# A change to a kernel

A Trainium2 kernel in raw Bass. Each change is traced through the code before it is run; then its result is given, and at the end why.

## The inputs

From the reference program:

~~~python
kernel_name = 'mk_metaformer_d1_conv_nchw512_r4_9ae4a3'
~~~

The reference program's inputs, by name, type and shape:

~~~text
x: float32 [16, 128, 48, 48]
L0_conv_norm_w: float32 [128]
L0_conv_norm_b: float32 [128]
L0_conv_fc1_w: float32 [128, 8]
L0_conv_fc1_b: float32 [8]
L0_conv_fc2_w: float32 [8, 128]
L0_conv_fc2_b: float32 [128]
L0_conv_Win: float32 [4, 32, 64]
L0_conv_conv_w: float32 [4, 32, 1, 3, 3]
L0_conv_conv_b: float32 [4, 32]
L0_conv_Wx: float32 [4, 10, 32]
L0_conv_Wdt: float32 [4, 32, 8]
L0_conv_dt_bias: float32 [4, 32]
L0_conv_A_log: float32 [4, 32, 1]
L0_conv_Dp: float32 [4, 32]
L0_conv_onorm_w: float32 [4, 32]
L0_conv_onorm_b: float32 [4, 32]
L0_conv_Wout: float32 [4, 32, 32]
L0_conv_proj_w: float32 [128, 128]
L0_conv_proj_b: float32 [128]
L0_conv_skip_scale: float32 [1]
L0_ffn_gate_weight: float32 [128, 16]
L0_ffn_w1: float32 [16, 128, 128]
L0_ffn_b1: float32 [16, 128]
L0_ffn_w2: float32 [16, 128, 128]
L0_ffn_b2: float32 [16, 128]
~~~

## The kernel

This version passes the check below. Parts that the changes do not touch are left out, as marked.

~~~python
from contextlib import ExitStack
import concourse.bass as bass
from concourse import mybir
ALU = mybir.AluOpType
ACT = mybir.ActivationFunctionType
AX_X = mybir.AxisListType.X
F32 = mybir.dt.float32
F32R = mybir.dt.float32r
U32 = mybir.dt.uint32
B, C, HH, WW = 16, 128, 48, 48
L = HH * WW
KD = 4
DC = C // KD
E, DFF = 16, 128
CAP = L // E * 2
R1 = C // 16
TH = 3
TL = L // TH
CH = TL // 2
CR = CH // WW
PW = WW + 2
PL = (HH + 2) * PW
SL = HH * PW
QL = L // 4
QH = QL // 2
NT = 6
TT = QL // NT
BG = 128 // E
SOFTPLUS_MAX = 40.0
MATS = ["J128", "CEN128", "CEN32", "J32", "IDENT", "WZ", "WXT", "WDTT", "WB", "WCC", "WOUT", "PROJ", "FC2"]
VECS = ["norm_w", "norm_b", "conv_b", "dt_bias", "A_log", "Dp", "onorm_w", "onorm_b", "proj_b", "fc1_b", "fc2_b",
        "skip", "eps_in", "eps_ln"]
def build_program(nc, x, mats, vecs, fc1, gate, winx, convw, w1, b1, w2, b2, out):
    x2_dram = nc.dram_tensor("x2_dram", (B, C, L), F32).ap()
    xf_parts = [nc.dram_tensor(f"xf_{n}", (B, C, L), F32).ap() for n in ("high", "low")]
    aff_dram = nc.dram_tensor("aff_dram", (B, E, L), F32).ap()
    gates_dram = nc.dram_tensor("gates_dram", (B, E, L), F32).ap()
    gate_parts = [nc.dram_tensor(f"gates_{n}", (B, E, L), F32).ap() for n in ("high", "low")]
    with ExitStack() as keep:
        def sb(name, shape, dt=F32):
            return keep.enter_context(nc.sbuf_tensor(name, shape, dt))
        psum = keep.enter_context(nc.psum_tensor("psum", [128, 8, 512], F32))
        route = Route(sb, keep.enter_context(nc.semaphore("search0")))
        mixer_phase(nc, psum, route, x, mats, vecs, fc1, gate, winx, convw, x2_dram, xf_parts, aff_dram, gates_dram, gate_parts)
        expert_phase(nc, psum, route, w1, w2, b1, b2, x2_dram, xf_parts, aff_dram, gates_dram, gate_parts, out)
def wait(eng, semaphore, value):
    if not isinstance(value, int) or value > 0:
        eng.wait_ge(semaphore, value)
def slot(psum, s):
    return psum[:, 2 * s:2 * s + 2, 0:CH]
def third(t):
    return slice(t * TL, (t + 1) * TL)
def halves(ap):
    return ap.rearrange("p (a n) -> p a n", a=2)
def done(b, t=TH - 1):
    return b * TH + (t + 1)
def in_order(k, image, c):
    if k % 2:
        image = image[:, ::-1, ::-1]
    if k >= 2:
        image = image.rearrange("p h w -> p w h")
    return image[:, c * CR:(c + 1) * CR, :]
class Route:
    BITS = 30
    STEP, INIT = 5, 2
    def __init__(self, sb, steps):
        self.steps = steps
        self.A = sb("affinities", [128, L])
        self.thr, self.cand, self.take, self.bit = (sb(n, [128, 1], U32) for n in ("thr", "cand", "take", "bit"))
        self.cnt = sb("cnt", [128, 1])
    def init(self, v, step):
        v.memset(self.thr[:], 0).then_inc(step, 1)
        v.memset(self.bit[:], 2 ** (self.BITS - 1)).then_inc(step, 1)
    def search(self, v, step, n, reached):
        base = n * self.STEP + self.INIT
        v.wait_ge(step, base)
        v.tensor_tensor(self.cand[:], self.thr[:], self.bit[:], ALU.bitwise_or).then_inc(step, 1)
        v.wait_ge(step, base + 1)
        v.tensor_scalar(reached, self.A[:], self.cand[:].bitcast(F32), 0.0, ALU.is_ge, ALU.add,
                        accum_out=self.cnt[:]).then_inc(step, 1)
        v.wait_ge(step, base + 2)
        v.tensor_scalar(self.take[:], self.cnt[:], float(CAP), self.bit[:], ALU.is_ge, ALU.mult).then_inc(step, 1)
        v.wait_ge(step, base + 3)
        v.tensor_tensor(self.thr[:], self.thr[:], self.take[:], ALU.bitwise_or).then_inc(step, 1)
        v.tensor_scalar(self.bit[:], self.bit[:], 1, None, ALU.logical_shift_right).then_inc(step, 1)
    def gates(self, v, step, stages, W, Q, gated):
        A, cnt, t = self.A[:], self.cnt[:], self.thr[:].bitcast(F32)
        n = self.INIT + self.BITS * self.STEP
        for stage in stages:
            if stage == 0:
                v.wait_ge(step, n)
                v.tensor_scalar(W, A, t, 0.0, ALU.is_gt, ALU.add, accum_out=cnt).then_inc(step, 1)
            elif stage == 1:
                v.wait_ge(step, n + 1)
                v.tensor_scalar(cnt, cnt, -1.0, float(CAP), ALU.mult, ALU.add).then_inc(step, 1)
                v.tensor_scalar(Q, A, t, None, ALU.is_equal).then_inc(step, 1)
            elif stage == 2:
                v.wait_ge(step, n + 3)
                v.tensor_tensor_scan(W, Q, Q, 0.0, ALU.add, ALU.max).then_inc(step, 1)
            elif stage == 3:
                v.wait_ge(step, n + 4)
                v.scalar_tensor_tensor(Q, W, cnt, Q, ALU.is_le, ALU.mult).then_inc(step, 1)
            elif stage == 4:
                v.wait_ge(step, n + 5)
                v.scalar_tensor_tensor(Q, A, t, Q, ALU.is_gt, ALU.add).then_inc(step, 1)
            elif stage == 5:
                v.wait_ge(step, n + 6)
# ... lines 108 to 111 left out
            else:
                v.wait_ge(step, n + 8)
                v.tensor_tensor(self.A[:].bitcast(F32R), W, Q, ALU.subtract).then_inc(gated, 1)
    def store_gates(self, sp, group, W, Q, gates_dram, gate_parts, stored):
        images = slice(group * BG, (group + 1) * BG)
        for dst, src in ((gates_dram, W), (gate_parts[0], Q), (gate_parts[1], self.A[:])):
            sp.dma_start(dst[images].rearrange("b e n -> (b e) n"), src).then_inc(stored, 16)
def mixer_phase(nc, psum, route, x, mats, vecs, fc1, gate, winx, convw, x2_dram, xf_parts, aff_dram, gates_dram,
                gate_parts):
    SEARCH_FROM = 10
    PER = route.BITS // (B - 1 - SEARCH_FROM)
    with ExitStack() as ctx:
        def sb(name, shape):
            return ctx.enter_context(nc.sbuf_tensor(name, shape, F32))
        def sem(name):
            return ctx.enter_context(nc.semaphore(name))
        m_all = sb("m_all", [128, len(MATS), 128])
        M = {n: m_all[:, i, :] for i, n in enumerate(MATS)}
        v_all = sb("v_all", [128, len(VECS)])
        V = {n: v_all[:, i:i + 1] for i, n in enumerate(VECS)}
# ... lines 132 to 141 left out
        X = [sb(f"X{i}", [128, L]) for i in range(2)]
        XS = [sb(f"XS{i}", [128, PL]) for i in range(2)]
        zsum = [sb(f"zsum{i}", [128, TH]) for i in range(2)]
        stack = sb("stack", [96, KD, SL])
        SQ = sb("SQ", [128, L])
        RS = sb("RS", [128, L])
        U = sb("U", [128, L])
        ZS = sb("ZS", [128, L])
        CLXM = sb("CLXM", [128, L])
        DH = sb("DH", [128, L])
        DA = sb("DA", [128, L])
        DU = sb("DU", [128, L])
        G = sb("G", [128, L])
        XF = G
        XF_HIGH, XF_LOW = (buf[:].bitcast(F32R) for buf in (ZS, DU))
        X2 = sb("X2", [128, L])
        se1 = sb("se1", [R1, 1])
        sex = sb("sex", [128, 1])
        s1 = sb("s1", [128, 3])
        LGT = sb("LGT", [128, QL])
# ... lines 162 to 164 left out
        names = ("consts a_loaded gates_ready gates_stored border_zero prep_exp prep_vec prep_mm prep_done x_loaded stacked x2_stored high_stored low_stored aff_stored "
# ... lines 166 to 168 left out
                 "yc_pe sq2 var2_pe ln2 rstd2 yn g "
                 "out_pe xm cen3_pe sq3 var3_pe ln3 rstd3 proj_pe pr x2 "
                 "cen4_pe sq4 var4_pe ln4 rstd4 xf xf_high xf_low "
                 "skipped dpu_pool dpu lg_pe lg_copy lgt_pe lg_max lg_sub lg_exp lg_sum lg_rec aff_ready afft_pe afft").split()
        S = {n: sem("m_" + n) for n in names}
        search = route.steps
        def run(eng, front, mid, tail, gate_of_last=None, begin_search=None):
            def pair(b0, searching, ends=False):
                for par in range(2):
                    b = b0 + par
                    last = ends and par == 1
                    mid(b, par, searching)
                    if not last:
                        front(b + 1, 1 - par)
                    tail(b, par, last, searching)
            front(0, 0)
            pair(0, False)
            if begin_search:
                with eng.Fori(1, SEARCH_FROM // 2) as i:
                    pair(i * 2, False)
                begin_search()
            with eng.Fori(SEARCH_FROM // 2 if begin_search else 1, B // 2 - 1) as i:
                pair(i * 2, True)
            pair(B - 2, True, ends=True)
            if gate_of_last:
                gate_of_last()
        def after_first(b):
            return not (isinstance(b, int) and b == 0)
        block = ctx.enter_context(nc.Block())
        @block.sync
        def _(sp):
            for dst, src in ((m_all[:], mats), (v_all[:], vecs), (fc1s[:], fc1), (gates[:, 0:E], gate),
                             (winxs[:], winx), (convws[:], convw)):
                sp.dma_start(dst, src).then_inc(S["consts"], 16)
            def load(b, par):
                sp.dma_start(X[par][:], x[b]).then_inc(S["x_loaded"], 16)
            def front(b, par):
                wait(sp, S["xs"], done(b))
                wait(sp, S["conv_pe"], b * TH)
                for j in range(3):
                    for k in range(KD):
                        sp.dma_start(stack[DC * j:DC * j + DC, k, :],
                                     XS[par][DC * k:DC * k + DC, j * PW:j * PW + SL]).then_inc(S["stacked"], 16)
            def mid(b, par, searching):
                if not (isinstance(b, int) and b == B - 1):
                    wait(sp, S["x2"], b * TH)
                    load(b + 1, 1 - par)
                if after_first(b):
                    store_affinities(b)
            def tail(b, par, last, searching):
                wait(sp, S["x2"], done(b))
                sp.dma_start(x2_dram[b], X2[:]).then_inc(S["x2_stored"], 16)
                wait(sp, S["xf_high"], done(b))
                sp.dma_start(xf_parts[0][b], ZS[:]).then_inc(S["high_stored"], 16)
                wait(sp, S["xf_low"], done(b))
                sp.dma_start(xf_parts[1][b], DU[:]).then_inc(S["low_stored"], 16)
            def store_affinities(b):
                wait(sp, S["afft"], b)
                for j in range(4):
                    sp.dma_start(aff_dram[b - 1, :, j * QL:(j + 1) * QL],
                                 LGT[32 * j:32 * j + E, :]).then_inc(S["aff_stored"], 16)
            def begin_search():
                wait(sp, S["aff_stored"], 64 * (SEARCH_FROM - 1))
                sp.dma_start(route.A[:], aff_dram[0:BG].rearrange("b e n -> (b e) n")).then_inc(S["a_loaded"], 16)
            load(0, 0)
            def gate_of_last():
                wait(sp, S["gates_ready"], 1)
                route.store_gates(sp, 0, XS[B % 2][:, 0:L], X[B % 2][:], gates_dram, gate_parts, S["gates_stored"])
                store_affinities(B)
            run(sp, front, mid, tail, gate_of_last, begin_search)
            for s in ("x2_stored", "high_stored", "low_stored"):
                wait(sp, S[s], 16 * B)
            wait(sp, S["aff_stored"], 64 * B)
            wait(sp, S["gates_stored"], 16 * 3)
        @block.gpsimd
        def _(pool):
            for i in range(2):
                nc.gpsimd.memset(XS[i][:], 0.0).then_inc(S["border_zero"], 1)
            nc.gpsimd.memset(aff[:], 0.0).then_inc(S["border_zero"], 1)
            nc.gpsimd.memset(gates[:, E:32], 0.0).then_inc(S["border_zero"], 1)
            def front(b, par):
                pass
            def mid(b, par, searching):
                wait(pool, S["low_stored"], b * 16)
                for t in range(TH):
                    wait(pool, S["delta"], done(b, t))
                    wait(pool, S["u"], done(b, t))
                    nc.gpsimd.tensor_tensor(DU[:, third(t)], DH[:, third(t)], U[:, third(t)],
                                            ALU.mult).then_inc(S["du_pool"], 1)
                for t in range(TH - 1):
                    wait(pool, S["hc"], done(b, t))
                    wait(pool, S["skipped"], b * (TH - 1) + (t + 1))
                    nc.gpsimd.tensor_tensor(DU[:, third(t)], DU[:, third(t)], CLXM[:, third(t)],
                                            ALU.add).then_inc(S["dpu_pool"], 1)
            def tail(b, par, last, searching):
                wait(pool, S["yc_pe"], done(b))
                for t in range(TH):
                    wait(pool, S["xf"], done(b, t))
                    wait(pool, S["xf_high"], done(b, t))
                    nc.gpsimd.tensor_tensor(XF_LOW[:, third(t)], XF[:, third(t)], ZS[:, third(t)],
                                            ALU.subtract).then_inc(S["xf_low"], 1)
            run(pool, front, mid, tail)
        @block.scalar
        def _(act):
            def rstd(ln, ps, b, t, out_sem, eps, scale=1.0):
                nc.scalar.activation(halves(RS[:, third(t)]), slot(psum, ps), ACT.Ln, bias=V[eps],
                                     scale=scale).then_inc(S[ln], 1)
                wait(act, S[ln], done(b, t))
                nc.scalar.activation(RS[:, third(t)], RS[:, third(t)], ACT.Exp, scale=-0.5).then_inc(S[out_sem], 1)
# ... lines 278 to 282 left out
            def norm(squares, rstds):
                squares(0)
                squares(1)
                rstds(0)
                squares(2)
                rstds(1)
                rstds(2)
            def front(b, par):
                def squares(t):
                    wait(act, S["cen1_pe"], done(b, t))
                    if after_first(b):
                        wait(act, S["var2_pe"], done(b - 1, t))
                    nc.scalar.activation(halves(SQ[:, third(t)]), slot(psum, 1 + t), ACT.Square).then_inc(S["sq1"], 1)
                def rstds(t):
                    wait(act, S["var1_pe"], done(b, t))
                    if after_first(b):
                        wait(act, S["yn"], done(b - 1, t))
                    rstd("ln1", 0, b, t, "rstd1", "eps_in", 1.0 + 1e-5)
# ... lines 301 to 306 left out
            def copy_logits(b):
                wait(act, S["lg_pe"], b)
                wait(act, S["aff_stored"], (b - 1) * 64)
                nc.scalar.activation(LGT[:].rearrange("p (a n) -> p a n", a=2), psum[:, 4:6, 0:QH],
                                     ACT.Copy).then_inc(S["lg_copy"], 1)
            def exp_logits(b):
                wait(act, S["lg_sub"], b)
                nc.scalar.activation(lg[:], lg[:], ACT.Exp).then_inc(S["lg_exp"], 1)
            def copy_affinities(b):
                wait(act, S["afft_pe"], b)
                nc.scalar.activation(LGT[:].rearrange("p (a n) -> p a n", a=2), psum[:, 4:6, 0:QH],
                                     ACT.Copy).then_inc(S["afft"], 1)
            def mid(b, par, searching):
# ... lines 320 to 338 left out
                def decay(t):
                    wait(act, S["delta"], done(b, t))
                    nc.scalar.activation(DA[:, third(t)], DH[:, third(t)], ACT.Exp, scale=a_neg).then_inc(S["decay"], 1)
                def skipped(t):
                    nc.scalar.activation(CLXM[:, third(t)], U[:, third(t)], ACT.Copy, scale=V["Dp"]).then_inc(S["skipped"], 1)
# ... lines 344 to 358 left out
                def squares(t):
                    if t == 1 and after_first(b):
                        copy_affinities(b)
                    wait(act, S["yc_pe"], done(b, t))
                    nc.scalar.activation(halves(SQ[:, third(t)]), slot(psum, 1 + t), ACT.Square).then_inc(S["sq2"], 1)
                def rstds(t):
                    wait(act, S["var2_pe"], done(b, t))
                    rstd("ln2", 0, b, t, "rstd2", "eps_ln")
                norm(squares, rstds)
            def tail(b, par, last, searching):
                for t in range(TH):
                    wait(act, S["cen3_pe"], done(b, t))
                    wait(act, *((S["var2_pe"], done(b, t)) if last else (S["var1_pe"], done(b + 1, t))))
                    nc.scalar.activation(halves(SQ[:, third(t)]), slot(psum, t), ACT.Square).then_inc(S["sq3"], 1)
                for t in range(TH):
                    wait(act, S["var3_pe"], done(b, t))
                    wait(act, *((S["yn"], done(b, t)) if last else (S["xn"], done(b + 1, t))))
                    rstd("ln3", (3, 0, 1)[t], b, t, "rstd3", "eps_ln")
                def squares(t):
                    wait(act, S["cen4_pe"], done(b, t))
                    wait(act, S["var3_pe"], done(b, t))
                    nc.scalar.activation(halves(SQ[:, third(t)]), slot(psum, 1 + t), ACT.Square).then_inc(S["sq4"], 1)
                def rstds(t):
                    wait(act, S["var4_pe"], done(b, t))
                    wait(act, S["pr"], done(b, t))
                    rstd("ln4", 0, b, t, "rstd4", "eps_ln")
# ... lines 385 to 389 left out
            def gate_of_last():
                copy_logits(B)
                exp_logits(B)
                copy_affinities(B)
            run(act, front, mid, tail, gate_of_last)
        @block.vector
        def _(dve):
            v = nc.vector
            wait(dve, S["consts"], 16 * 6)
            for dx in range(3):
                v.tensor_tensor(wconv[:, :, dx, :], winxs[:], convws[:, :, dx, :], ALU.mult).then_inc(S["prep_vec"], 1)
            v.tensor_scalar(projw[:], M["PROJ"], V["norm_w"], None, ALU.mult).then_inc(S["prep_vec"], 1)
            v.tensor_scalar(fc2_neg, V["fc2_b"], -1.0, None, ALU.mult).then_inc(S["prep_vec"], 1)
            wait(dve, S["prep_exp"], 1)
            v.tensor_scalar(a_neg, a_exp, -1.0, None, ALU.mult).then_inc(S["prep_vec"], 1)
            wait(dve, S["prep_mm"], 3)
            v.tensor_copy(wdelta[:], psum[:, 0, 0:128]).then_inc(S["prep_done"], 1)
            v.tensor_copy(projc[:], psum[:, 2, 0:128]).then_inc(S["prep_done"], 1)
            v.tensor_tensor(proj_c, psum[:, 4, 0:1], V["proj_b"], ALU.add).then_inc(S["prep_done"], 1)
            wait(dve, S["prep_vec"], 6)
            wait(dve, S["prep_done"], 3)
            wait(dve, S["border_zero"], 4)
            def interior(par, t):
                return XS[par][:].rearrange("p (h w) -> p h w", w=PW)[:, 1 + 16 * t:17 + 16 * t, 1:1 + WW]
            def rows(ap):
                return ap.rearrange("p (a h w) -> p a h w", a=2, w=WW)
            def ps_rows(s):
                return slot(psum, s).rearrange("p a (h w) -> p a h w", w=WW)
            def front(b, par):
                for t in range(TH):
                    wait(dve, S["rstd1"], done(b, t))
                    v.scalar_tensor_tensor(interior(par, t).rearrange("p (a h) w -> p a h w", a=2), ps_rows(1 + t),
                                           V["norm_w"], rows(RS[:, third(t)]), ALU.mult, ALU.mult).then_inc(S["xn"], 1)
            def mid(b, par, searching):
# ... lines 424 to 426 left out
                for t in range(TH):
                    wait(dve, S["pre_pe"], done(b, t))
                    v.tensor_scalar(halves(CLXM[:, third(t)]), slot(psum, (3, 0, 1)[t]), V["dt_bias"], SOFTPLUS_MAX,
                                    ALU.add, ALU.min).then_inc(S["clamped"], 1)
                if after_first(b):
                    shift_logits(b)
                wait(dve, S["yc_pe"], b * TH)
                def delta(t):
                    wait(dve, S["sp_ln"], done(b, t))
                    v.scalar_tensor_tensor(halves(DH[:, third(t)]), slot(psum, (3, 0, 1)[t]), V["dt_bias"],
                                           halves(CLXM[:, third(t)]), ALU.add, ALU.max).then_inc(S["delta"], 1)
                def dbu(t):
                    wait(dve, S["bc_pe"], done(b, t))
                    wait(dve, S["du_pool"], done(b, t))
                    v.tensor_tensor(halves(DU[:, third(t)]), halves(DU[:, third(t)]), slot(psum, (3, 0, 1)[t]),
                                    ALU.mult).then_inc(S["dbu"], 1)
                def scan(t):
                    wait(dve, S["decay"], done(b, t))
                    wait(dve, S["dbu"], done(b, t))
                    if t:
                        wait(dve, S["h"], done(b, t - 1))
                    v.tensor_tensor_scan(DH[:, third(t)], DA[:, third(t)], DU[:, third(t)],
                                         DH[:, t * TL - 1:t * TL] if t else 0.0, ALU.mult, ALU.add).then_inc(S["h"], 1)
                def hc(t):
                    wait(dve, S["cc_pe"], done(b, t))
                    wait(dve, S["h"], done(b, t))
                    v.tensor_tensor(halves(DU[:, third(t)]), halves(DH[:, third(t)]), slot(psum, (2, 3, 0)[t]),
                                    ALU.mult).then_inc(S["hc"], 1)
# ... lines 455 to 469 left out
                v.scalar_tensor_tensor(DU[:, third(TH - 1)], U[:, third(TH - 1)], V["Dp"], DU[:, third(TH - 1)],
                                       ALU.mult, ALU.add).then_inc(S["dpu"], 1)
                wait(dve, S["sex_exp"], b + 1)
                wait(dve, S["xm"], b * TH)
                v.tensor_scalar(s1[:, 0:1], sex[:], 1.0, None, ALU.add).then_inc(S["se_add"], 1)
                wait(dve, S["se_add"], b * 2 + 1)
                v.reciprocal(s1[:, 1:2], s1[:, 0:1]).then_inc(S["se_add"], 1)
# ... lines 477 to 480 left out
                for t in range(TH):
# ... lines 482 to 486 left out
                    v.scalar_tensor_tensor(G[:, third(t)], G[:, third(t)], V["onorm_b"], ZS[:, third(t)],
                                           ALU.add, ALU.mult).then_inc(S["g"], 1)
                if searching:
                    find_gates(b, par, range(3, 4))
            def tail(b, par, last, searching):
# ... lines 492 to 500 left out
                for t in range(TH):
# ... lines 502 to 506 left out
                    v.scalar_tensor_tensor(X2[:, third(t)], X2[:, third(t)], proj_c, X[par][:, third(t)],
                                           ALU.add, ALU.add).then_inc(S["x2"], 1)
                if searching:
                    find_gates(b, par, range(5, PER + 2 * (isinstance(b, int) and b == B - 1)))
                wait(dve, S["out_pe"], done(b))
                for t in range(TH):
                    wait(dve, S["rstd4"], done(b, t))
                    v.tensor_tensor(halves(XF[:, third(t)]), slot(psum, 1 + t), halves(RS[:, third(t)]),
                                    ALU.mult).then_inc(S["xf"], 1)
            def banks(ap):
                return ap.rearrange("p (a i) j -> p a (i j)", a=2)
            def shift_logits(b):
                wait(dve, S["lgt_pe"], b)
                lp = psum[0:TT, 4:6, 0:NT // 2 * 128].rearrange("p a (g e) -> p a g e", e=32)[:, :, :, 0:E]
                v.tensor_reduce(banks(lgst[:, 0]), lp, AX_X, ALU.max).then_inc(S["lg_max"], 1)
                wait(dve, S["lg_max"], b)
                v.tensor_tensor(lg[:].rearrange("p (a i) j e -> p a (i j) e", a=2), lp,
                                banks(lgst[:, 0]).unsqueeze(3).to_broadcast([TT, 2, NT * 2, E]),
                                ALU.subtract).then_inc(S["lg_sub"], 1)
            def affinities(b):
                wait(dve, S["lg_exp"], b)
                v.tensor_reduce(lgst[:, 1], lg[:], AX_X, ALU.add).then_inc(S["lg_sum"], 1)
                wait(dve, S["lg_sum"], b)
                v.reciprocal(lgst[:, 2], lgst[:, 1]).then_inc(S["lg_rec"], 1)
                wait(dve, S["lg_rec"], b)
                wait(dve, S["afft_pe"], b - 1)
                v.tensor_tensor(aff[:, :, :, 0:E], lg[:], lgst[:, 2].unsqueeze(3).to_broadcast([TT, NT, 4, E]),
                                ALU.mult).then_inc(S["aff_ready"], 1)
            def begin_search():
                route.init(v, search)
                wait(dve, S["a_loaded"], 16)
            def find_gates(b, par, stages):
                if isinstance(b, int) and b == B - 1:
                    route.gates(v, search, stages, XS[1 - par][:, 0:L], X[1 - par][:], S["gates_ready"])
                else:
                    for n in stages:
                        route.search(v, search, (b - SEARCH_FROM) * PER + n, DA[:])
            def gate_of_last():
                shift_logits(B)
                affinities(B)
            run(dve, front, mid, tail, gate_of_last, begin_search)
        @block.tensor
        def _(pe):
            mm = nc.tensor.matmul
            def full(s, w, src, t):
                for a in range(2):
                    last = mm(psum[:, 2 * s + a, 0:CH], w, src[:, t * TL + a * CH:t * TL + (a + 1) * CH],
                              start=True, stop=True)
                return last
# ... lines 556 to 562 left out
            def norm(centre, variance):
                centre(0)
                centre(1)
                variance(0)
                centre(2)
                variance(1)
                variance(2)
            def front(b, par):
                wait(pe, S["x_loaded"], b * 16 + 16)
                def centre(t):
                    if after_first(b):
                        wait(pe, S["yn"], done(b - 1, t))
                    full(1 + t, M["CEN128"], X[par], t).then_inc(S["cen1_pe"], 1)
                def variance(t):
                    wait(pe, S["sq1"], done(b, t))
                    if t:
                        wait(pe, S["ln1"], done(b, t - 1))
                    elif after_first(b):
                        wait(pe, S["ln2"], done(b - 1))
                    full(0, M["J128"], SQ, t).then_inc(S["var1_pe"], 1)
                norm(centre, variance)
            def logits(b):
                wait(pe, S["xf"], b * TH)
                for a in range(2):
                    for j in range(4):
                        at = j * QL + a * QH
                        last = mm(psum[32 * j:32 * j + 32, 4 + a, 0:QH], gates[:], XF[:, at:at + QH], start=True, stop=True)
                last.then_inc(S["lg_pe"], 1)
            def transpose_logits(b):
                wait(pe, S["lg_copy"], b)
                for n in range(NT):
                    bank, col = 4 + n // 3, n % 3 * 128
                    last = nc.tensor.transpose(psum[0:TT, bank, col:col + 128], LGT[:, n * TT:(n + 1) * TT], M["IDENT"])
                last.then_inc(S["lgt_pe"], 1)
            def transpose_affinities(b):
                wait(pe, S["aff_ready"], b)
                for n in range(NT):
                    bank, col = 4 + n // 3, n % 3 * TT
                    last = nc.tensor.transpose(psum[:, bank, col:col + TT], aff[:, n].rearrange("p j e -> p (j e)"),
                                               M["IDENT"][0:TT, 0:TT])
                last.then_inc(S["afft_pe"], 1)
            def mid(b, par, searching):
# ... lines 605 to 641 left out
                def spread_b(t):
                    wait(pe, S["delta"], done(b, t))
                    full((3, 0, 1)[t], M["WB"], U, t).then_inc(S["bc_pe"], 1)
                def spread_c(t):
                    if t == 0:
                        wait(pe, S["sex_exp"], b + 1)
                    else:
                        wait(pe, S["dbu"], done(b, t - 1))
                    full((2, 3, 0)[t], M["WCC"], U, t).then_inc(S["cc_pe"], 1)
# ... lines 651 to 658 left out
                def centre(t):
                    if t == 0:
                        wait(pe, S["dbu"], done(b))
                    if t == 1 and after_first(b):
                        transpose_affinities(b)
                        wait(pe, S["afft"], b)
                    if t < TH - 1:
                        wait(pe, S["dpu_pool"], b * (TH - 1) + (t + 1))
                    else:
                        wait(pe, S["dpu"], b + 1)
                    full(1 + t, M["CEN32"], DU, t).then_inc(S["yc_pe"], 1)
                def variance(t):
                    wait(pe, S["sq2"], done(b, t))
                    if t == 0:
                        wait(pe, S["hc"], done(b))
                    else:
                        wait(pe, S["ln2"], done(b, t - 1))
                    full(0, M["J32"], SQ, t).then_inc(S["var2_pe"], 1)
                norm(centre, variance)
            def tail(b, par, last_image, searching):
                wait(pe, S["g"], done(b))
                for t in range(TH):
                    wait(pe, *((S["yn"], done(b, t)) if last_image else (S["xn"], done(b + 1, t))))
                    for a in range(2):
                        for k in range(KD):
                            seq = G[:].rearrange("p (h w) -> p h w", w=WW)
                            last = mm(psum[32 * k:32 * k + 32, 2 * (1 + t) + a, 0:CH], M["WOUT"][:, 32 * k:32 * k + 32],
                                      in_order(k, seq, 2 * t + a), start=True, stop=True)
                    last.then_inc(S["out_pe"], 1)
                wait(pe, *((S["ln2"], done(b)) if last_image else (S["ln1"], done(b + 1))))
                for t in range(TH):
                    wait(pe, S["xm"], done(b, t))
                    full(t, M["CEN128"], CLXM, t).then_inc(S["cen3_pe"], 1)
                for t in range(TH):
                    wait(pe, S["sq3"], done(b, t))
                    full((3, 0, 1)[t], M["J128"], SQ, t).then_inc(S["var3_pe"], 1)
                for t in range(TH):
                    if t:
                        wait(pe, S["ln3"], done(b, t - 1))
                    full((2, 3, 0)[t], projc[:], CLXM, t).then_inc(S["proj_pe"], 1)
                def centre(t):
                    if t == 0:
                        wait(pe, S["ln3"], done(b))
                    wait(pe, S["x2"], done(b, t))
                    full(1 + t, M["CEN128"], X2, t).then_inc(S["cen4_pe"], 1)
                def variance(t):
                    wait(pe, S["sq4"], done(b, t))
                    if t == 0:
                        wait(pe, S["pr"], done(b))
                    else:
                        wait(pe, S["ln4"], done(b, t - 1))
                    full(0, M["J128"], SQ, t).then_inc(S["var4_pe"], 1)
                norm(centre, variance)
            def gate_of_last():
                logits(B)
                transpose_logits(B)
                wait(pe, S["lg_sub"], B)
                transpose_affinities(B)
            run(pe, front, mid, tail, gate_of_last)
def expert_phase(nc, psum, route, w1, w2, b1, b2, x2_dram, xf_parts, aff_dram, gates_dram, gate_parts, out):
    P = B // 2
    TP = 2 * TH
    UN = TP * E
    GROUP_P = BG // 2
    SEARCHED = 3
    PER = Route.BITS // SEARCHED
    LAG_PARTS = 1
    LAG_OUT = 3
    LAG_FIN = 4
    NH, NGB = 4, 4
    LOADS = 7
    R3 = 64 + E
    with ExitStack() as ctx:
        def sb(name, shape, dt=F32):
            return ctx.enter_context(nc.sbuf_tensor(name, shape, dt))
        def sem(name):
            return ctx.enter_context(nc.semaphore(name))
        w1p = [sb(f"w1p{i}", [128, E, DFF], F32R) for i in range(2)]
        w2p = [sb(f"w2p{i}", [128, E, C], F32R) for i in range(2)]
        b1s = sb("b1s", [128, E])
        b2s = sb("b2s", [R3, C])
        b2p = sb("b2p", [R3, C], F32R)
        W, Q = sb("W", [128, L]), sb("Q", [128, L])
        XFP = [[sb(f"xfp{t}_{i}", [128, TL], F32R) for i in range(2)] for t in range(TH)]
        X2 = [sb(f"x2{t}", [128, TL]) for t in range(TH)]
        GRP = [sb(f"grp{t}", [R3, TL], F32R) for t in range(TH)]
        GQ = [sb(f"gq{t}", [128, E // 4, TL]) for t in range(TH)]
        Hd_all = sb("hd_all", [128, NH, TL])
        Hd = [Hd_all[:, i, :] for i in range(NH)]
        HP = [[sb(f"hp{i}_{j}", [128, TL], F32R) for j in range(2)] for i in range(NH)]
        GB_all = sb("gb_all", [128, NGB, TL])
        GB = [GB_all[:, i, :] for i in range(NGB)]
        whole = [m[:].rearrange("p a n -> p (a n)")[:, 0:E * 128].rearrange("p (e n) -> p e n", e=E)
                 for m in (Hd_all, GB_all)]
        loaded, stored = [sem(f"e_loaded{t}") for t in range(TH)], [sem(f"e_stored{t}") for t in range(TH)]
        pool_turn = sem("e_pool_turn")
        w_loaded = [sem(f"e_w_loaded{n}") for n in range(2)]
        b_loaded, w_high, w_low, zeros, b2_high, b2_low = (
            sem("e_" + n) for n in ("b_loaded", "w_high", "w_low", "zeros", "b2_high", "b2_low"))
        a_loaded, gates_ready, gates_stored = sem("e_a_loaded"), sem("e_gates_ready"), sem("e_gates_stored")
        search1 = sem("e_search1")
        layer1, gelu, gates_spread, gated, high, low, layer2, fin = (
            sem("e_" + n) for n in ("layer1", "gelu", "gates_spread", "gated", "high", "low", "layer2", "fin"))
        block = ctx.enter_context(nc.Block())
        def units(eng, step, lag):
            for u in range(UN):
                step(0, u, False)
            with eng.Fori(1, P) as p:
                for u in range(UN):
                    step(p, u, False)
            for u in range(lag):
                step(P, u, True)
        def behind(p, u, lag):
            if u >= lag:
                return not (isinstance(p, int) and p == P), p, u - lag
            return not (isinstance(p, int) and p == 0), p - 1, u - lag + UN
        def thirds(p, th):
            return p * TP + (th + 1)
        def inputs(p, th):
            return (p * 2 + (th // TH + 1)) * (16 * LOADS)
        @block.sync
        def _(sp):
            def load(p, th):
                t, b = th % TH, p * 2 + th // TH
                for part, src in zip(XFP[t], xf_parts):
                    sp.dma_start(part[:].bitcast(F32), src[b, :, third(t)]).then_inc(loaded[t], 16)
                sp.dma_start(GQ[t][0:97:32, :, :],
                             gates_dram[b, :, third(t)].rearrange("(q j) n -> q j n", q=4)).then_inc(loaded[t], 16)
                for row, n in ((0, 0), (32, 0), (64, 1)):
                    sp.dma_start(GRP[t][row:row + E, :].bitcast(F32), gate_parts[n][b, :, third(t)]).then_inc(loaded[t], 16)
                sp.dma_start(X2[t][:], x2_dram[b, :, third(t)]).then_inc(loaded[t], 16)
            def store(p, th):
                t, b = th % TH, p * 2 + th // TH
                sp.wait_ge(fin, thirds(p, th))
                sp.dma_start(out[b, :, third(t)], X2[t][:]).then_inc(stored[t], 16)
                sp.wait_ge(stored[t], (b + 1) * 16)
            def pairs(first, end):
                with sp.Fori(first, end) as p:
                    for th in range(TP):
                        store(p, th - TH)
                        load(p, th)
            sp.dma_start(whole[0], w1).then_inc(w_loaded[0], 16)
            sp.dma_start(whole[1], w2).then_inc(w_loaded[1], 16)
            sp.dma_start(b1s[:], b1).then_inc(b_loaded, 16)
            sp.wait_ge(zeros, 1 + TH)
            for row in (0, 32, 64):
                sp.dma_start(b2s[row:row + E, :], b2).then_inc(b_loaded, 16)
            for t in range(TH):
                load(0, t)
            sp.dma_start(route.A[:], aff_dram[BG:B].rearrange("b e n -> (b e) n")).then_inc(a_loaded, 16)
            for t in range(TH):
                store(0, t)
                load(0, t + TH)
            pairs(1, GROUP_P)
            sp.wait_ge(gates_ready, 1)
            route.store_gates(sp, 1, W[:], Q[:], gates_dram, gate_parts, gates_stored)
            sp.wait_ge(gates_stored, 16 * 3)
            pairs(GROUP_P, P)
            for t in range(TH):
                store(P, t - TH)
        @block.gpsimd
        def _(pool):
            def step(p, u, late):
                th, e = divmod(u, E)
                if e == 0:
                    pool.wait_ge(loaded[th % TH], inputs(p, th))
                wait(pool, gated, p * UN + (u - NGB + 1))
                wait(pool, gates_spread, p * UN + u)
                pool.sem_inc(pool_turn, 1)
                q, j = divmod(e, 4)
                nc.gpsimd.partition_broadcast(GB[u % NGB], GQ[th % TH][32 * q:32 * q + 1, j, :]).then_inc(gates_spread, 1)
            pool.wait_ge(w_high, 2)
            nc.gpsimd.tensor_tensor(w2p[1][:], whole[1], w2p[0][:].bitcast(F32), ALU.subtract).then_inc(w_low, 1)
            pool.wait_ge(w_low, 2)
            units(pool, step, 0)
        @block.tensor
        def _(pe):
            def product(s, weights, parts, before=False, close=True):
                passes = [(0, 0), (0, 1), (1, 0)]
                for n, (i, j) in enumerate(passes):
                    for a in range(2):
                        last = nc.tensor.matmul(psum[:, 2 * s + a, 0:CH], weights[i], parts[j][:, a * CH:(a + 1) * CH],
                                                start=(n == 0 and not before), stop=(n == 2 and close))
                return last
            def step(p, u, late):
                if not late:
                    th, e = divmod(u, E)
                    if e == 0:
                        pe.wait_ge(loaded[th % TH], inputs(p, th))
                    wait(pe, gelu, p * UN + (u - 1))
                    product(u % 2, [w[:, e, :] for w in w1p], XFP[th % TH]).then_inc(layer1, 1)
                there, p, u = behind(p, u, LAG_OUT)
                if not there:
                    return
                th, e = divmod(u, E)
                s = 2 + th % 2
                if e == 0:
                    wait(pe, fin, thirds(p, th - 2))
                    for a in range(2):
                        nc.tensor.matmul(psum[:, 2 * s + a, 0:CH], b2p[:], GRP[th % TH][:, a * CH:(a + 1) * CH],
                                         start=True, stop=False)
                pe.wait_ge(low, p * UN + (u + 1))
                product(s, [w[:, e, :] for w in w2p], HP[u % NH], before=True, close=(e == E - 1)).then_inc(layer2, 1)
            pe.wait_ge(w_low, 2)
            pe.wait_ge(b2_low, 1)
            units(pe, step, LAG_OUT)
        @block.scalar
        def _(act):
            def step(p, u, late):
                if not late:
                    e = u % E
                    act.wait_ge(layer1, p * UN + (u + 1))
                    wait(act, low, p * UN + (u - NH + 1))
                    nc.scalar.activation(halves(Hd[u % NH]), slot(psum, u % 2), ACT.Gelu_apprx_tanh,
                                         bias=b1s[:, e:e + 1]).then_inc(gelu, 1)
                there, p, u = behind(p, u, LAG_PARTS)
                if not there:
                    return
                act.wait_ge(gated, p * UN + (u + 1))
                wait(act, layer2, p * UN + (u - NH + 1))
                nc.scalar.activation(HP[u % NH][0][:], Hd[u % NH], ACT.Copy).then_inc(high, 1)
            for n, parts in enumerate((w1p, w2p)):
                act.wait_ge(w_loaded[n], 16)
                nc.scalar.activation(parts[0][:], whole[n], ACT.Copy).then_inc(w_high, 1)
            act.wait_ge(b_loaded, 64)
            nc.scalar.activation(b2p[:], b2s[:], ACT.Copy).then_inc(b2_high, 1)
            act.wait_ge(w_low, 2)
            units(act, step, LAG_PARTS)
        @block.vector
        def _(dve):
            v = nc.vector
            def step(p0, u0, late):
                there, p, u = behind(p0, u0, LAG_FIN)
                if there and u % E == E - 1:
                    th = u // E
                    t = th % TH
                    dve.wait_ge(layer2, p * UN + (u + 1))
                    dve.wait_ge(loaded[t], inputs(p, th))
                    v.tensor_tensor(halves(X2[t][:]), slot(psum, 2 + th % 2), halves(X2[t][:]), ALU.add).then_inc(fin, 1)
                if not late:
                    dve.wait_ge(gelu, p0 * UN + (u0 + 1))
                    dve.wait_ge(gates_spread, p0 * UN + (u0 + 1))
                    v.tensor_tensor(Hd[u0 % NH], Hd[u0 % NH], GB[u0 % NGB], ALU.mult).then_inc(gated, 1)
                there, p, u = behind(p0, u0, LAG_PARTS)
                if there:
                    dve.wait_ge(high, p * UN + (u + 1))
                    v.tensor_tensor(HP[u % NH][1][:], Hd[u % NH], HP[u % NH][0][:].bitcast(F32),
                                    ALU.subtract).then_inc(low, 1)
            def pair(p, searching=False, gates=False):
                for u in range(UN):
                    step(p, u, False)
                    n, at = divmod(u, UN // PER)
                    if searching and at == 4 and n < PER:
                        route.search(v, search1, p * PER + n, Q[:])
                    if gates and at == 4 and n < 8:
                        route.gates(v, search1, [n], W[:], Q[:], gates_ready)
            for g in GRP:
                v.memset(g[:].bitcast(F32), 0.0).then_inc(zeros, 1)
            v.memset(b2s[:], 0.0).then_inc(zeros, 1)
            route.init(v, search1)
            dve.wait_ge(w_high, 1)
            v.tensor_tensor(w1p[1][:], whole[0], w1p[0][:].bitcast(F32), ALU.subtract).then_inc(w_low, 1)
            dve.wait_ge(b2_high, 1)
            rows = slice(32, 32 + E)
            v.tensor_tensor(b2p[rows, :], b2s[rows, :], b2p[rows, :].bitcast(F32), ALU.subtract).then_inc(b2_low, 1)
            dve.wait_ge(w_low, 2)
            dve.wait_ge(a_loaded, 16)
            pair(0, searching=True)
            with dve.Fori(1, SEARCHED) as p:
                pair(p, searching=True)
            pair(SEARCHED, gates=True)
            with dve.Fori(SEARCHED + 1, P) as p:
                pair(p)
            for u in range(LAG_FIN):
                step(P, u, True)
def kernel(**inputs):
    import numpy as np
    import concourse.bacc as bacc
    from concourse.bass_utils import run_bass_kernel_spmd as run
    w = {n: np.asarray(a) for n, a in inputs.items()}
    p = {n.removeprefix("L0_conv_"): a for n, a in w.items() if n.startswith("L0_conv_")}
    f = {n.removeprefix("L0_ffn_"): a for n, a in w.items() if n.startswith("L0_ffn_")}
    f32 = np.float32
    def blocks(of, rows=DC, cols=DC):
        m = np.zeros((128, 128), f32)
        for k in range(KD):
            m[k * rows:(k + 1) * rows, k * cols:(k + 1) * cols] = of(k)
        return m
# ... lines 947 to 954 left out
    m["WDTT"] = blocks(lambda k: p["Wdt"][k].T, 8, DC)
    m["WB"] = blocks(lambda k: np.broadcast_to(p["Wx"][k, 8][:, None], (DC, DC)))
    m["WCC"] = blocks(lambda k: np.broadcast_to(p["Wx"][k, 9][:, None], (DC, DC)))
    m["WOUT"] = blocks(lambda k: p["Wout"][k])
    m["PROJ"] = p["proj_w"]
    m["FC2"][:R1] = p["fc2_w"]
    vecs = np.zeros((128, len(VECS)), f32)
    for i, n in enumerate(VECS):
        if n == "skip":
            vecs[:, i] = p["skip_scale"][0]
        elif n == "eps_in":
            vecs[:, i] = 1e-5 * 1e-6
        elif n == "eps_ln":
            vecs[:, i] = 1e-5
        else:
            flat = p[n].reshape(-1)
            vecs[:len(flat), i] = flat
    winx = np.tile(p["Win"][:, :, :DC].transpose(1, 0, 2), (3, 1, 1))
    taps = p["conv_w"][:, :, 0].transpose(2, 0, 3, 1)
    convw = np.repeat(taps, DC, axis=0)
    arrays = {
        "x": w["x"].reshape(B, C, L),
        "mats": np.stack([m[n] for n in MATS], axis=1),
        "vecs": vecs,
        "fc1": p["fc1_w"],
        "gate": f["gate_weight"],
        "winx": winx,
        "convw": convw,
        "w1": f["w1"].transpose(1, 0, 2),
        "b1": f["b1"].T,
        "w2": f["w2"].transpose(1, 0, 2),
        "b2": f["b2"],
    }
    arrays = {n: np.ascontiguousarray(a) for n, a in arrays.items()}
    nc = bacc.Bacc("TRN2", target_bir_lowering=False, num_devices=1)
    args = [nc.dram_tensor("in_" + n, a.shape, mybir.dt.from_np(a.dtype), kind="ExternalInput").ap()
            for n, a in arrays.items()]
    out = nc.dram_tensor("out", (B, C, L), F32, kind="ExternalOutput").ap()
# ... lines 993 to 996 left out
~~~

## The check

Each version is built for the chip and then run in the instruction-level simulator with its race detector on. The run must end, and the outputs must be finite and agree with the reference within bounds. A version can fail by a data race, a semaphore race, a deadlock, NaN or inf, wrong values, a read of memory that it has not written, or a refusal by the build. The simulator fills memory that was never written with NaN and refuses most reads of bytes that still belong to an earlier tile.

## Change 1, to the kernel above

~~~diff
--- before.py
+++ after.py
@@ -31,7 +31,6 @@
 VECS = ["norm_w", "norm_b", "conv_b", "dt_bias", "A_log", "Dp", "onorm_w", "onorm_b", "proj_b", "fc1_b", "fc2_b",
         "skip", "eps_in", "eps_ln"]
 def build_program(nc, x, mats, vecs, fc1, gate, winx, convw, w1, b1, w2, b2, out):
-    x2_dram = nc.dram_tensor("x2_dram", (B, C, L), F32).ap()
     xf_parts = [nc.dram_tensor(f"xf_{n}", (B, C, L), F32).ap() for n in ("high", "low")]
     aff_dram = nc.dram_tensor("aff_dram", (B, E, L), F32).ap()
     gates_dram = nc.dram_tensor("gates_dram", (B, E, L), F32).ap()
@@ -41,8 +40,8 @@
             return keep.enter_context(nc.sbuf_tensor(name, shape, dt))
         psum = keep.enter_context(nc.psum_tensor("psum", [128, 8, 512], F32))
         route = Route(sb, keep.enter_context(nc.semaphore("search0")))
-        mixer_phase(nc, psum, route, x, mats, vecs, fc1, gate, winx, convw, x2_dram, xf_parts, aff_dram, gates_dram, gate_parts)
-        expert_phase(nc, psum, route, w1, w2, b1, b2, x2_dram, xf_parts, aff_dram, gates_dram, gate_parts, out)
+        mixer_phase(nc, psum, route, x, mats, vecs, fc1, gate, winx, convw, out, xf_parts, aff_dram, gates_dram, gate_parts)
+        expert_phase(nc, psum, route, w1, w2, b1, b2, xf_parts, aff_dram, gates_dram, gate_parts, out)
 def wait(eng, semaphore, value):
     if not isinstance(value, int) or value > 0:
         eng.wait_ge(semaphore, value)
@@ -715,7 +714,7 @@
                 wait(pe, S["lg_sub"], B)
                 transpose_affinities(B)
             run(pe, front, mid, tail, gate_of_last)
-def expert_phase(nc, psum, route, w1, w2, b1, b2, x2_dram, xf_parts, aff_dram, gates_dram, gate_parts, out):
+def expert_phase(nc, psum, route, w1, w2, b1, b2, xf_parts, aff_dram, gates_dram, gate_parts, out):
     P = B // 2
     TP = 2 * TH
     UN = TP * E
@@ -725,8 +724,9 @@
     LAG_PARTS = 1
     LAG_OUT = 3
     LAG_FIN = 4
+    LAG_STORE = 6
     NH, NGB = 4, 4
-    LOADS = 7
+    LOADS = 6
     R3 = 64 + E
     with ExitStack() as ctx:
         def sb(name, shape, dt=F32):
@@ -740,7 +740,9 @@
         b2p = sb("b2p", [R3, C], F32R)
         W, Q = sb("W", [128, L]), sb("Q", [128, L])
         XFP = [[sb(f"xfp{t}_{i}", [128, TL], F32R) for i in range(2)] for t in range(TH)]
-        X2 = [sb(f"x2{t}", [128, TL]) for t in range(TH)]
+        YS = [sb(f"ys{t}", [128, TL]) for t in range(TH)]
+        rows_of = sb("rows_of", [128, B, TH], U32)
+        out_rows = out.rearrange("b c (t n) -> (b c t) n", t=TH)
         GRP = [sb(f"grp{t}", [R3, TL], F32R) for t in range(TH)]
         GQ = [sb(f"gq{t}", [128, E // 4, TL]) for t in range(TH)]
         Hd_all = sb("hd_all", [128, NH, TL])
@@ -757,6 +759,7 @@
             sem("e_" + n) for n in ("b_loaded", "w_high", "w_low", "zeros", "b2_high", "b2_low"))
         a_loaded, gates_ready, gates_stored = sem("e_a_loaded"), sem("e_gates_ready"), sem("e_gates_stored")
         search1 = sem("e_search1")
+        rows_ready = sem("e_rows_ready")
         layer1, gelu, gates_spread, gated, high, low, layer2, fin = (
             sem("e_" + n) for n in ("layer1", "gelu", "gates_spread", "gated", "high", "low", "layer2", "fin"))
         block = ctx.enter_context(nc.Block())
@@ -786,16 +789,12 @@
                              gates_dram[b, :, third(t)].rearrange("(q j) n -> q j n", q=4)).then_inc(loaded[t], 16)
                 for row, n in ((0, 0), (32, 0), (64, 1)):
                     sp.dma_start(GRP[t][row:row + E, :].bitcast(F32), gate_parts[n][b, :, third(t)]).then_inc(loaded[t], 16)
-                sp.dma_start(X2[t][:], x2_dram[b, :, third(t)]).then_inc(loaded[t], 16)
-            def store(p, th):
-                t, b = th % TH, p * 2 + th // TH
+            def freed(p, th):
                 sp.wait_ge(fin, thirds(p, th))
-                sp.dma_start(out[b, :, third(t)], X2[t][:]).then_inc(stored[t], 16)
-                sp.wait_ge(stored[t], (b + 1) * 16)
             def pairs(first, end):
                 with sp.Fori(first, end) as p:
                     for th in range(TP):
-                        store(p, th - TH)
+                        freed(p, th - TH)
                         load(p, th)
             sp.dma_start(whole[0], w1).then_inc(w_loaded[0], 16)
             sp.dma_start(whole[1], w2).then_inc(w_loaded[1], 16)
@@ -807,7 +806,7 @@
                 load(0, t)
             sp.dma_start(route.A[:], aff_dram[BG:B].rearrange("b e n -> (b e) n")).then_inc(a_loaded, 16)
             for t in range(TH):
-                store(0, t)
+                freed(0, t)
                 load(0, t + TH)
             pairs(1, GROUP_P)
             sp.wait_ge(gates_ready, 1)
@@ -815,10 +814,16 @@
             sp.wait_ge(gates_stored, 16 * 3)
             pairs(GROUP_P, P)
             for t in range(TH):
-                store(P, t - TH)
+                sp.wait_ge(stored[t], B * 16)
         @block.gpsimd
         def _(pool):
-            def step(p, u, late):
+            def add_to_out(p, th, spread):
+                t, b = th % TH, p * 2 + th // TH
+                pool.wait_ge(gates_spread, spread)
+                pool.wait_ge(fin, thirds(p, th))
+                nc.gpsimd.indirect_dma_start(out_rows, bass.IndirectOffsetOnAxis(rows_of[:, b, t:t + 1], 0), YS[t][:], None,
+                                             compute_op=ALU.add).then_inc(stored[t], 16)
+            def step(p, u):
                 th, e = divmod(u, E)
                 if e == 0:
                     pool.wait_ge(loaded[th % TH], inputs(p, th))
@@ -827,10 +832,19 @@
                 pool.sem_inc(pool_turn, 1)
                 q, j = divmod(e, 4)
                 nc.gpsimd.partition_broadcast(GB[u % NGB], GQ[th % TH][32 * q:32 * q + 1, j, :]).then_inc(gates_spread, 1)
+                spread = p * UN + u + 1
+                there, p, u = behind(p, u, LAG_STORE)
+                if there and u % E == E - 1:
+                    add_to_out(p, u // E, spread)
+            nc.gpsimd.iota(rows_of[:], [[C * TH, B], [1, TH]], base=0, channel_multiplier=TH).then_inc(rows_ready, 1)
+            pool.wait_ge(rows_ready, 1)
             pool.wait_ge(w_high, 2)
             nc.gpsimd.tensor_tensor(w2p[1][:], whole[1], w2p[0][:].bitcast(F32), ALU.subtract).then_inc(w_low, 1)
             pool.wait_ge(w_low, 2)
-            units(pool, step, 0)
+            for p in range(P):
+                for u in range(UN):
+                    step(p, u)
+            add_to_out(P - 1, TP - 1, P * UN)
         @block.tensor
         def _(pe):
             def product(s, weights, parts, before=False, close=True):
@@ -893,8 +907,8 @@
                     th = u // E
                     t = th % TH
                     dve.wait_ge(layer2, p * UN + (u + 1))
-                    dve.wait_ge(loaded[t], inputs(p, th))
-                    v.tensor_tensor(halves(X2[t][:]), slot(psum, 2 + th % 2), halves(X2[t][:]), ALU.add).then_inc(fin, 1)
+                    wait(dve, stored[t], (p * 2 + th // TH) * 16)
+                    v.tensor_copy(halves(YS[t][:]), slot(psum, 2 + th % 2)).then_inc(fin, 1)
                 if not late:
                     dve.wait_ge(gelu, p0 * UN + (u0 + 1))
                     dve.wait_ge(gates_spread, p0 * UN + (u0 + 1))
~~~

### Trace

**Step 1. The diff, hunk by hunk.**
- `build_program`: `x2_dram` goes. The mixer gets `out` in that place and `expert_phase` loses the argument.
- Constants: `LAG_STORE = 6`; `LOADS` goes from 7 to 6.
- Buffers: `X2[t]` becomes `YS[t]`, same shape. New are `rows_of` [128, 16, 3] U32 and the view `out_rows` [6144, 768].
- Semaphores: `rows_ready` is added. `stored[t]` is now incremented by Pool's DMA.
- Sync: the X2 load, the store and the wait on `stored` go. `freed` waits only on `fin`. The tail waits `stored[t] >= 256`.
- Pool: `iota`, `add_to_out` (indirect accumulate DMA), and Python loops instead of `units`.
- - Vector: `tensor_tensor` with `ALU.add` from PSUM and X2 becomes `tensor_copy` to `YS[t]`. The wait on `loaded` becomes a wait on `stored`.

**Step 2. Is `out` complete before it is accumulated onto?** The mixer's sync writes all of it with `sp.dma_start(x2_dram[b], X2[:])`, b = 0 to 15, and ends with `wait(sp, S[s], 16 * B)` for `x2_stored`. Only afterwards does sync issue `sp.dma_start(whole[0], w1)`. ScalarE waits `w_loaded`, increments `w_high`, and Pool waits `w_high` at 2 before its loops. That chain orders every first store before every accumulate, even without counting on a barrier between the blocks.

**Step 3. Row indices.** `out_rows` has row (b·128 + c)·3 + t. The iota gives 384·b + t + 3·partition, which is the same number. The largest is 5760 + 381 + 2 = 6143, inside 6144. One DMA names 128 distinct rows, and each (b, t) occurs once, so every element receives exactly one addend. The Trainium skill warns that repeated destination indices within an accumulating DMA lose addends; none repeat here. `rows_of` is written in full by the iota, and `pool.wait_ge(rows_ready, 1)` precedes every use. Accumulate issued from GpSimd is the legal path for this operation, F32 to F32 with no cast.

**Step 4. Which thirds does Pool add, and when?** With u - 6 ≡ 15 mod 16, the triggers are u = 21, 37, 53, 69, 85 for th = 0 to 4, and u = 5 of the next pair for th = 5 (5 - 6 + 96 = 95). For p = 0, u = 5, `behind` returns false because p is the integer 0. For p = 7, th 0 to 4 come in the loop, and `add_to_out(P - 1, TP - 1, P * UN)` covers th 5. That makes 48 DMAs, 16 per t, so `stored[t]` ends at 256, the value of sync's last wait.

`spread = p * UN + u + 1` is computed before p and u are rebound. At p = 1, u = 5 it is 102, exactly the number of broadcasts issued so far, so the wait can be met.

**Step 5. Can Pool's wait on `fin` deadlock?** Take th = 0, whose last unit is 15. At u = 21 Pool has issued broadcast 21, which needed `gated` 19 (units 0 to 18). It then waits `fin` 1. Vector does that at step 19, before its own multiply of unit 19, needing `layer2` 16. PE supplies that at step 18, after `layer1` of 18 and `low` 16. Those need broadcasts up to 18 only, all issued. ScalarE's `high` for unit 15 follows at its step 16. No edge returns to Pool's blocked position.

Vector's new wait for (p, th) is `stored[t] >= 16·b`. At th = 3, p = 0, vector step 67, it needs 16 on `stored[0]`, whose DMA Pool issued at u = 21. At the tail, `fin` 48 comes in vector's late step 3 and needs no broadcast beyond 95. The gate computation in pair 3 finishes at u = 67 and does not depend on pair 4's loads, which sync holds until `gates_ready`.

**Step 6. YS reuse.** `YS[t]` is written by `v.tensor_copy(...).then_inc(fin, 1)`, and the DMA reads it after `pool.wait_ge(fin, thirds(p, th))`. The rewrite one image later waits 16·b. For p = 1, th = 0, b = 2 the value is 32, meaning both earlier DMAs on `stored[0]` finished. The next DMA on that semaphore cannot start before the `fin` that follows this wait. Hence one DMA per semaphore is in flight, and its partial increments cannot fill an earlier wait.

**Step 7. Removed waits.** Sync's wait on `stored` used to protect X2 from the reload; X2 is gone. For XFP, GQ and GRP, `freed` waits `fin`, which follows the third's last `layer2`. That matmul follows the bias matmul reading GRP, the layer 1 products reading XFP, and, through `low`, `gated` and `gates_spread`, the broadcasts reading GQ. Loads into them are therefore ordered.

Vector's wait on `loaded` also went, but the copy reads no loaded buffer. The count is 2 + 1 + 3 = 6 DMAs, matching `LOADS`. Pool and PE wait `loaded[t]` ahead of that `fin`, so the next load's increments come after both waits.

**Step 8. PSUM.** The copy reads slot 2 or 3 after the closing `layer2`. PE reuses the slot after `fin` for th - 2. Slots and banks are unchanged, and a PSUM source with SBUF output is legal for VectorE.

**Step 9. Space.** `rows_of` adds 192 bytes per partition; YS equals X2. The expert allocations plus the route come to about 185 KB, against roughly 208 KiB usable.

**Step 10. Are consecutive accumulates a race?** The DMA for th and that for th + 1 use different `stored` semaphores, and nothing orders them. The Trainium skill warns that an accumulating DMA loses another write to the same bytes while in flight. Here th and th + 1 differ in t or in b, so their row sets are disjoint. A detector that took the destination as the whole of `out_rows` instead of the indexed rows would report them; the printed lines do not settle that treatment. By the memory actually touched, no conflict exists.

**Step 11. Weighing.** Counts, indices, reuse and lags close. The riskiest access is the accumulate onto `out` beside another accumulate still in flight; the distinct indices from `iota(rows_of[:], [[C * TH, B], [1, TH]], ...)` separate them, and `wait(sp, S[s], 16 * B)` closes the mixer side. The forecast is a pass, with a coarse treatment of indirect destinations as the remaining route to a reported data race.

Verdict before the run: it passes the check (chance of passing: 77 in 100).

### Result

The version failed with a data race.

~~~text
RaceCondition: Serialization hazard (Pool instruction with Q7 core 2 reading SBUF partitions 32-47 then Pool instruction with Q7 core 0 reading SBUF partitions 32-47): the earlier instruction completes at semaphore $187 >= 16 and engine Pool has only waited for $187 >= 0 when the current instruction issues; two Q7 cores both reading, or both writing, the same 16 SBUF partitions at the same time can corrupt data and hang the Pool engine (seen on trn2 hardware). Make the Pool engine wait for the earlier instruction's completion before it issues the current one.
Earlier instruction:
I-5129 :  PL DMACopy out=[dt.float32@out_set:[[768, 6144], [1, 768]]] in=[dt.float32@ys0_set:[[768, 128], [1, 768]], dt.uint32@rows_of_set:[[48, 128], [1, 1]], R[Pool_last_index_5127]] queue=qPoolDynamic mode=Copy oob_is_err=True cce_op=AluOpType.add single_packet=False ant_dge_precooked=False  update:S[e_stored0]+=16
Current instruction:
I-5133 :  PL PartitionBroadcast out=[dt.float32@gb_all_set+1536:[[3072, 128], [1, 768]]] in=[dt.float32@gq1_set+99840:[[3072, 1], [1, 768]]] isa_opcode=240 verify=True op_name=PartitionBroadcast _channels=128  update:S[e_gates_spread]++1
~~~

## Trying a fix

The earlier instruction is image 0's accumulate from `ys0`, with offsets `rows_of` and completion on `e_stored0`. The current one broadcasts from `gq1_set+99840`: 99840 = 32·3072 + 2·768, so partition 32, j = 2, q = 1, which is e = 6 of th 1, unit 22. Pool issues the accumulate at u = 21, then waits only for `gates_spread` and `gated`. In the DMA, core 2 reads partitions 32-47; in the broadcast, cores are counted from source partition 32, so core 0 reads them. The added `indirect_dma_start` set this off: `spread` orders earlier broadcasts before it, but nothing orders its completion before the next one. A repair must make Pool wait for `stored[t]`. Inside `add_to_out` one wait covers every call and also separates successive accumulates; image b's DMA ends at (b + 1)·16.

~~~diff
--- before.py
+++ after.py
@@ -824,4 +824,5 @@
                 nc.gpsimd.indirect_dma_start(out_rows, bass.IndirectOffsetOnAxis(rows_of[:, b, t:t + 1], 0), YS[t][:], None,
                                              compute_op=ALU.add).then_inc(stored[t], 16)
+                pool.wait_ge(stored[t], (b + 1) * 16)
             def step(p, u):
                 th, e = divmod(u, E)
~~~

Each `stored[t]` gets one DMA per image, so the wait counts exactly the DMA just issued and Pool issues no broadcast beside it. The DMA has already met its `fin` condition and needs no later Pool instruction, so no deadlock cycle arises. The wait adds no space and leaves the final count at 256. It also removes the overlap of accumulates questioned in step 10. What remains is a fault that this early stop hid, such as the simulator's treatment of accumulation onto `out`. Chance of passing: 88 in 100.

The patched version passed the check.

The run confirms that one completion wait in `add_to_out` cures the fault; the patched version was not run on a chip. It gives up the overlap of each accumulate with the next broadcast and of accumulates with each other. The call after the loops precedes no broadcast, so its wait is extra beside sync's `sp.wait_ge(stored[t], B * 16)`. The try says "must make Pool wait for `stored[t]`"; a wait on another semaphore ordered after that completion would also serve.

## Why change 1 failed

Two Q7 cores may not read the same 16 partitions at once. The message states this rule as a hazard seen on trn2 hardware, so it can harm a chip too. The Trainium skill's GPSIMD reference says that consecutive Pool instructions do not synchronise the cores. Before the change the stores went out from sync, and each `partition_broadcast` waited for the one before it through `gates_spread`.

The trace in hindsight. No step asked what orders the new DMA against the Pool instruction that follows it. Step 5 treated the broadcasts only as a source of deadlock, and step 10 asked only whether two accumulates meet in `out`. The printed code had the evidence: `add_to_out` waits `gates_spread` before the DMA, but no wait for its completion follows on Pool. The source `GQ[th % TH][32 * q:32 * q + 1, j, :]` starts at another partition than the DMA's SBUF operands whenever q is not 0, which shifts the core map.

Step 11 put the remaining risk on coarse indirect destinations, while the message is about SBUF reads. Steps 3, 4 and 6 recount correctly. Step 5 miscounts one wait: by `wait(pool, gated, p * UN + (u - NGB + 1))`, broadcast 21 needs `gated` 18 (units 0 to 17), not 19. Its conclusion that there is no deadlock stands, and the patched version ran to its end.

To carry over. When a DMA issued from GpSimd is placed among Pool compute instructions, look at the Pool instructions before and after it for pairs in which two different Q7 cores both read, or both write, the same 16 SBUF partitions; operands that start at different partitions can bring this about. In each such pair Pool must have waited for the earlier completion, directly or through a wait ordered after it, or have executed an explicit drain, before it issues the later instruction.
